# A change to a kernel

A Trainium2 kernel in raw Bass for eight cores. Each change is traced through the code before it is run; then its result is given, and at the end why.

## The inputs

From the reference program:

~~~python
kernel_name = 'mk_seq_preln_d1_jaxref_1024_9df861'
~~~

The reference program's inputs, by name, type and shape, before any split over the cores:

~~~text
L0_attn_x: float32 [4, 4096, 1024]
L0_attn_W_qkv: float32 [3072, 1024]
L0_attn_conv_w: float32 [3072, 1, 4]
L0_attn_W_z: float32 [1024, 1024]
L0_attn_W_b: float32 [16, 1024]
L0_attn_W_a: float32 [16, 1024]
L0_attn_dt_bias: float32 [16]
L0_attn_A_log: float32 [16]
L0_attn_W_out: float32 [1024, 1024]
L0_ffn_G1_R: float32 [1, 32, 4, 32]
L0_ffn_G2_R: float32 [4, 16, 1, 16]
L0_ffn_G1_I: float32 [1, 32, 4, 32]
L0_ffn_G2_I: float32 [4, 16, 1, 16]
L0_ffn_bias_real: float32 [512]
L0_ffn_bias_imag: float32 [512]
~~~

## The kernel

This version passes the check below. Parts that the changes do not touch are left out, as marked.

~~~python
import numpy as np
import contextlib
import concourse.bass as bass
import concourse.mybir as mybir
F32 = mybir.dt.float32
BF16 = mybir.dt.bfloat16
AF = mybir.ActivationFunctionType
ALU = mybir.AluOpType
H, HD, D, CDIM = 16, 64, 1024, 3072
TT = 512
SPLIT = 5
NCH = 4
MASKNEG = -57344.0
NW, ND, NP, NK = 5, 6, 7, 4
def host_prep(inputs):
    f = lambda k: np.asarray(inputs[k], np.float32)
    x = f("L0_attn_x")
    W_qkv, conv_w, W_z = f("L0_attn_W_qkv"), f("L0_attn_conv_w"), f("L0_attn_W_z")
    W_b, W_a, W_out = f("L0_attn_W_b"), f("L0_attn_W_a"), f("L0_attn_W_out")
    dtb, alog = f("L0_attn_dt_bias"), f("L0_attn_A_log")
    br, bi = f("L0_ffn_bias_real"), f("L0_ffn_bias_imag")
    wall = np.concatenate([W_qkv, W_z], 0)
    wcat = np.ascontiguousarray(
        wall.reshape(32, 128, 8, 128).transpose(0, 3, 2, 1).reshape(32, 128, 1024))
    wout = np.ascontiguousarray(
        W_out.T.reshape(8, 128, 1024).transpose(1, 0, 2).reshape(128, 8192))
    wab = np.ascontiguousarray(
        np.concatenate([W_a, W_b], 0).reshape(32, 8, 128).transpose(2, 1, 0).reshape(128, 256))
    cw = np.ascontiguousarray(
        conv_w[:, 0, :].reshape(24, 128, 4).transpose(1, 0, 2).reshape(128, 96))
    p = np.arange(128)
    r = p % 32
    isa = (r < 16).astype(np.float32)
    hh = r % 16
    prow = np.zeros((128, 2), np.float32)
    prow[:, 0] = np.where(isa > 0, dtb[hh], 0.0)
    prow[:, 1] = np.where(isa > 0, alog[hh], 0.0)
    sel = np.zeros((128, 128), np.float32)
    mask32 = np.zeros((128, 32), np.float32)
    for q in range(128):
        if r[q] < 16:
            par = r[q] % 2
            sel[q, par * 64:(par + 1) * 64] = 1.0
            mask32[q, (q // 32) * 8 + r[q] // 2] = 1.0
    bones = np.zeros((128, 8, 32), np.float32)
    bones32 = np.zeros((128, 8, 32), np.float32)
    for cc in range(8):
        for par in range(2):
            bones[par * 64:(par + 1) * 64, cc, 16 * (cc % 2) + par] = 1.0
            bones32[par * 64:(par + 1) * 64, cc, 2 * cc + par] = 1.0
    blk = np.tile(np.repeat(np.eye(64, dtype=np.float32), 2, axis=1), (1, 4))
    mrow = np.tile(np.where(np.arange(128)[None, :] < 2 * np.arange(64)[:, None],
                            np.float32(MASKNEG), np.float32(0.0)), (1, 16))
    ind16 = -np.repeat(np.eye(16, dtype=np.float32), 128, axis=1)
    def t1(G1):
        g = np.transpose(G1[0], (2, 1, 0)).reshape(4, 8, 4, 32)
        return np.repeat(g, 16, axis=1).transpose(1, 0, 2, 3).reshape(128, 512)
    def t2(G2):
        g = np.transpose(G2[:, :, 0, :], (2, 0, 1)).reshape(16, 64)
        return np.tile(g, (8, 1))
    common = dict(
        wcat=wcat, woutd=wout, wab=wab, cw=cw, prow=prow,
        sel=sel, mask32=mask32,
        bones=bones.reshape(128, 256), bonesq=(bones * 0.004096).reshape(128, 256),
        bones32=bones32.reshape(128, 256),
        i128=np.eye(128, dtype=np.float32),
        ind48=np.tile(ind16, (3, 1)),
        ones3=np.concatenate([np.ones((3, 512), np.float32), blk]),
        mrow=mrow,
        biasri=np.concatenate([br, bi]).reshape(1, 1024),
        t1r=t1(f("L0_ffn_G1_R")), t2r=t2(f("L0_ffn_G2_R")),
        t1i=t1(f("L0_ffn_G1_I")), t2i=t2(f("L0_ffn_G2_I")),
    )
    common = {k: np.ascontiguousarray(v, dtype=np.float32) for k, v in common.items()}
    in_maps = []
    for core in range(8):
# ... lines 77 to 82 left out
class Lane:
    def __init__(self, eng, name, sem):
        self.e = eng
        self.name = name
        self.h = sem
        self.v = 0
        self.seen = {}
    def mark(self, ins):
        ins.then_inc(self.h, 1)
        self.v += 1
        return (self, self.v)
    def need(self, *toks):
        for tok in toks:
            if tok is None:
                continue
            src, val = tok
            if val <= 0 or self.seen.get(src.name, 0) >= val:
                continue
            self.e.wait_ge(src.h, val)
            self.seen[src.name] = val
class Slot:
    def __init__(self, name, sem, begun):
        self.name = name
        self.h = sem
        self.v = 16 * begun
    def go(self, lane, out, in_):
        lane.e.dma_start(out=out, in_=in_).then_inc(self.h, 16)
        self.v += 16
        return (self, self.v)
    def gotr(self, lane, out, in_):
        lane.e.dma_start_transpose(out=out, in_=in_).then_inc(self.h, 16)
        self.v += 16
        return (self, self.v)
    @property
    def tok(self):
        return (self, self.v)
def build_program():
    nc = bass.Bass("TRN2", target_bir_lowering=False)
    es = contextlib.ExitStack()
    def din(name, shape):
        return nc.dram_tensor(name, list(shape), F32, kind="ExternalInput").ap()
    def dint(name, shape, dt):
        return nc.dram_tensor(name, list(shape), dt, kind="Internal").ap()
    d_x = din("x", [8 * TT, D])
    d_half = nc.dram_tensor("half", [1, 1], mybir.dt.int32, kind="ExternalInput").ap()
    d_w = din("wcat", [32, 128, 1024])
    d_wout = din("woutd", [128, 8192])
    d_wab = din("wab", [128, 256])
    d_cw = din("cw", [128, 96])
    d_prow = din("prow", [128, 2])
    d_sel = din("sel", [128, 128])
    d_mask32 = din("mask32", [128, 32])
    d_bones = din("bones", [128, 256])
    d_bonesq = din("bonesq", [128, 256])
    d_bones32 = din("bones32", [128, 256])
    d_i128 = din("i128", [128, 128])
    d_ind48 = din("ind48", [48, 2048])
    d_ones3 = din("ones3", [67, 512])
    d_mrow = din("mrow", [64, 2048])
    d_bias = din("biasri", [1, 1024])
    d_t1 = [din("t1r", [128, 512]), din("t1i", [128, 512])]
    d_t2 = [din("t2r", [128, 64]), din("t2i", [128, 64])]
    y = nc.dram_tensor("y", [SPLIT * TT, D], F32, kind="ExternalOutput").ap()
    wscr = dint("wscr", [32, 128, 1024], BF16)
    dscr = dint("dscr", [24, 128, 512], BF16)
    ascr = dint("ascr", [SPLIT, 4, 32, 3, 2, 128], BF16)
    escr = dint("escr", [SPLIT, 16, 4, 128], BF16)
    rscr = dint("rscr", [SPLIT * NCH, 2, 8, 128], F32)
    sb = lambda name, shape, dt=BF16: es.enter_context(nc.sbuf_tensor(name, shape, dt))[:]
    wout = sb("s_wout", [128, 8, 1024])
    wbig = sb("s_wbig", [128, 8, 1024])
    wr = [sb(f"s_w{i}", [128, 1024]) for i in range(NW)]
    dr = [sb(f"s_d{i}", [128, 512]) for i in range(ND)]
    lnxT = [sb(f"s_lnxT{i}", [128, 8, TT]) for i in range(2)]
    pre = sb("s_pre", [128, NP, 516])
    halo = sb("s_halo", [128, 24, 4])
    lhalo = sb("s_lhalo", [128, 8, 4])
    post = [sb(f"s_post{i}", [128, NCH, 24 * 128]) for i in range(2)]
    zT = sb("s_zT", [128, 8, TT])
    ksq = [sb(f"s_ksq{i}", [128, TT]) for i in range(NK)]
    qsq = sb("s_qsq", [128, 8, 128])
    eb = sb("s_eb", [128, 8, TT])
    xa = [sb(f"s_xa{i}", [128, D], F32) for i in range(2)]
    x2 = [sb(f"s_x2{i}", [128, D], F32) for i in range(3)]
    lnx = [sb(f"s_lnx{i}", [128, D]) for i in range(2)]
    ln2 = sb("s_ln2", [128, D])
    ln2T = [sb(f"s_ln2T{i}", [128, 8, 128]) for i in range(2)]
    vtok = sb("s_vtok", [128, 1024])
    ktil = sb("s_ktil", [128, 1024])
    dsb = sb("s_dsb", [128, 2048])
    o2 = dsb[:, 0:1024]
    og = sb("s_og", [128, 1024])
    gated = sb("s_gated", [128, 1024])
    rb = sb("s_rb", [128, 8, 128], F32)
    S_f = sb("s_S", [128, 512], F32)
    S_b = sb("s_Sb", [128, 512])
    ind51 = sb("s_ind51", [115, 2048])
    b3 = [sb(f"s_b3{i}", [115, TT]) for i in range(2)]
    gx = sb("s_gx", [128, 256], F32)
    gA = sb("s_gA", [128, 256], F32)
    gEK = gx[:, 0:128]
    gEA = sb("s_gEA", [128, 128])
    a3 = sb("s_a3", [128, 3, 256])
    ekT = [sb(f"s_ekT{i}", [128, 64], F32) for i in range(2)]
    gam = [sb(f"s_gam{i}", [128, 32], F32) for i in range(2)]
    gcol = sb("s_gcol", [128, 1], F32)
    rhs32 = sb("s_rhs32", [128, 32], F32)
    ssb = sb("s_ssb", [128, 128], F32)
    r32 = ssb
    bnA = [sb(f"s_bnA{i}", [128, 16], F32) for i in range(2)]
    bnB = [sb(f"s_bnB{i}", [128, 16], F32) for i in range(2)]
    wab = sb("s_wab", [128, 8, 32])
    cw = sb("s_cw", [128, 24, 4], F32)
    prow = sb("s_prow", [128, 4], F32)
    sel = sb("s_sel", [128, 128], F32)
    mask32 = sb("s_mask32", [128, 32], F32)
    bones = sb("s_bones", [128, 8, 32])
    bonesq = sb("s_bonesq", [128, 8, 32])
# ... lines 201 to 209 left out
    pRG = es.enter_context(nc.psum_tensor("pRG", [128, 2048], F32))[:]
    pR = [pRG[:, 512 * i:512 * i + 512] for i in range(3)]
    pG = pRG[:, 1536:2048]
    pA = es.enter_context(nc.psum_tensor("pA", [128, 1024], F32))[:]
    pB = es.enter_context(nc.psum_tensor("pB", [128, 1024], F32))[:]
    pAb = pA.bitcast(BF16)
    sems = {}
    def sem(name):
        if name not in sems:
            sems[name] = es.enter_context(nc.semaphore(name))
        return sems[name]
    def slots(name, n):
        return [Slot(f"{name}{i}", sem(f"{name}{i}"), f"{name}{i}" in begun) for i in range(n)]
    begun = set()
    def begin(eng, name, out, in_):
        eng.dma_start(out=out, in_=in_).then_inc(sem(name), 16)
        begun.add(name)
    def boot():
        begin(nc.sync, "qxa0", xa[0], d_x[0:128, :])
        begin(nc.gpsimd, "qc5", i128b, d_i128)
    def emit(NPRE, NOWN):
        NT = NPRE + NOWN
        P = Lane(nc.tensor, "mP", sem("mP"))
        V = Lane(nc.vector, "mV", sem("mV"))
        S = Lane(nc.scalar, "mS", sem("mS"))
        G = Lane(nc.gpsimd, "mG", sem("mG"))
        Y = Lane(nc.sync, "mY", sem("mY"))
        q_w, q_wc, q_ws = slots("qw", NW), slots("qwc", NW), slots("qws", NW)
        q_d, q_ds = slots("qd", ND), slots("qds", ND)
        q_xa, q_x2 = slots("qxa", 4), slots("qx2", 3)
        q_tr, q_tr2 = slots("qtr", 2), slots("qtq", 2)
        q_y, q_yl = slots("qy", 3), slots("qyl", 2)
        q_c = slots("qc", 22)
        q_a, q_e = slots("qa", 1)[0], slots("qe", 4)
        q_b3 = slots("qb", 3)
        q_i = slots("qi", 1)[0]
        q_eb = slots("qeb", 2)
        q_r = slots("qr", 2)
        q_rb = slots("qrb", 2)
        q_tv, q_tk = slots("qtv", 2), slots("qtk", 2)
        c_i = [6]
        def cload(lane, out, in_):
            c_i[0] += 1
            return q_c[c_i[0] - 1].go(lane, out, in_)
        def xrow(m):
            return d_x[m * 128:(m + 1) * 128, :]
        def xbuf(m):
            return x2[m - 2] if m in (2, 3) else xa[m % 2]
        xa_tok, norm_tok = {}, {}
        def x_load(m):
            if m >= 4 * NT or m in xa_tok:
                return
            Y.need(norm_tok.get(m - 4 if m in (4, 5) else m - 2))
            xa_tok[m] = q_xa[m if m in (2, 3) else m % 2].go(Y, xbuf(m), xrow(m))
        xa_tok[0] = q_xa[0].tok
        t_i128b = q_c[5].tok
        t_wab = q_c[0].go(G, wab.rearrange("p a b -> p (a b)"), d_wab)
        w0_tok = q_wc[0].go(G, wr[0], d_w[8])
        xa_tok[1] = q_xa[1].go(Y, xa[1], xrow(1))
        t_i128f = q_c[1].go(Y, i128f, d_i128)
        t_cw = q_c[2].go(Y, cw.rearrange("p a b -> p (a b)"), d_cw)
        xa_tok[2] = q_xa[2].go(Y, xbuf(2), xrow(2))
        t_prow = q_c[3].go(Y, prow[:, 0:2], d_prow)
        xa_tok[3] = q_xa[3].go(Y, xbuf(3), xrow(3))
        t_bones32 = q_c[4].go(G, bones32.rearrange("p a b -> p (a b)"), d_bones32)
        t_sel = cload(Y, sel, d_sel)
        t_mask32 = cload(Y, mask32, d_mask32)
        zero_reg = nc.gpsimd.to_reg(0.0)
        w_tok, d_tok = {}, {}
# ... lines 279 to 289 left out
        def cc_order(u):
            if u < NPRE:
                return list(range(8, 24))
            return list(range(8, 24)) + list(range(0, 8)) + list(range(24, 32))
# ... lines 294 to 310 left out
        def w_keep(i):
            if i not in w_tok:
                return
            u, cc = w_uses[i]
            if wscr_tok[cc] is None:
                Y.need(w_tok[i])
                wscr_tok[cc] = q_ws[i % NW].go(Y, wscr[cc], wr[i % NW])
# ... lines 318 to 336 left out
        def ln1_stats(m):
            if m >= 4 * NT:
                return
            bn = bnA[m % 2]
            V.need(xa_tok[m], norm_tok.get(m - 2))
            V.e.bn_stats(out=bn[:, 0:6], in_=xbuf(m)[:, 0:512])
            t = V.mark(V.e.bn_stats(out=bn[:, 6:12], in_=xbuf(m)[:, 512:1024]))
            V.need(t)
            st_tok[m] = V.mark(V.e.bn_aggr(out=bn[:, 12:14], in_=bn[:, 0:12]))
        def rstd(bn, tok):
            S.need(tok)
            t = S.mark(S.e.activation(out=bn[:, 14:15], in_=bn[:, 13:14], func=AF.Ln, bias=EPS5))
            S.need(t)
            return S.mark(S.e.activation(out=bn[:, 15:16], in_=bn[:, 14:15], func=AF.Exp,
                                         scale=-0.5))
        rs_tok = {}
        def ln1_rstd(m):
            if m < 4 * NT:
                rs_tok[m] = rstd(bnA[m % 2], st_tok[m])
        first_ps = {}
        def ln1_first(m):
            k, pb = first_ps[m]
            S.need(tr_tok[m])
            tr_tok[m] = ring_free[k] = S.mark(S.e.copy(
                out=lnxT[0][:, :, m * 128:(m + 1) * 128],
                in_=pb.rearrange("p (a b) -> p a b", a=8)))
        def ln1_norm(m):
            if m >= 4 * NT:
                return
            u, c = m // 4, m % 4
            bn = bnA[m % 2]
            V.need(rs_tok[m], tr_tok.get(m - 2))
            norm_tok[m] = V.mark(V.e.tensor_scalar(
                out=lnx[m % 2], in0=xbuf(m), scalar1=bn[:, 12:13], scalar2=bn[:, 15:16],
                op0=ALU.subtract, op1=ALU.mult))
            if m < 4:
                P.need(norm_tok[m], t_i128b)
                k, ps = ring()
                pb = ps.bitcast(BF16)
                for dc in range(8):
                    ins = P.e.transpose(out=pb[:, dc * 128:(dc + 1) * 128],
                                        in_=lnx[m % 2][:, dc * 128:(dc + 1) * 128],
                                        identity=i128b)
                tr_tok[m] = P.mark(ins)
                first_ps[m] = (k, pb)
                x_load(m + 4 if m < 2 else m + 2)
                return
            Y.need(norm_tok[m], stream_done.get(u - 2))
            tr_tok[m] = q_tr[m % 2].gotr(Y, lnxT[u % 2][:, :, c * 128:(c + 1) * 128], lnx[m % 2])
            x_load(m + 2)
        ring_free = [None, None, None]
        ring_i = [0]
        def ring():
            i = ring_i[0] % 3
            ring_i[0] += 1
            P.need(ring_free[i])
            return i, pR[i]
# ... lines 394 to 396 left out
        def spos(u, cc):
            return (cc - 8) % 24
        def own_halo(u, cc):
            return u == NPRE > 0 and cc < 8
        def halo_in(u, E):
            k = len([cc for cc in E if not own_halo(u, cc)])
            V.need(*[conv_tok[x] for x in pre_user if x is not None])
            if k:
                p0 = spos(u, E[0])
                V.need(halo_saved[0])
                halo_tok[u] = V.mark(V.e.tensor_copy(out=pre[:, 0:k, 0:3],
                                                     in_=halo[:, p0:p0 + k, 0:3]))
        def halo_out(u, E):
            p0, k = spos(u, E[0]), len(E)
            V.need(*[evac_tok[(u, cc)] for cc in E[-2:]], halo_tok[u])
            halo_saved[0] = V.mark(V.e.tensor_copy(out=halo[:, p0:p0 + k, 0:3],
                                                   in_=pre[:, 0:k, 512:515]))
        silu_tok, ksq_tok, k2_tok, z_tok = {}, {}, {}, {}
        att_done = {}
        og_tok = {}
# ... lines 417 to 486 left out
        def zproj(u, cc):
            i, k, ps, t = proj_mm(u, cc)
            proj_tok[(u, cc)] = t
            w_keep(i + 2)
            w_issue(i + NW)
            S.need(t, og_tok.get(4 * (u - 1 - NPRE) + 3))
            z_tok[(u, cc)] = ring_free[k] = S.mark(S.e.activation(
                out=zT[:, cc - 24, :], in_=ps, func=AF.Silu))
# ... lines 495 to 547 left out
        def gates_b3(u):
            if u < NPRE:
                return
            G.need(sA["st"], D_tok.get(4 * (u - 2 - NPRE) + 3))
            for s3 in range(3):
                q_b3[s3].go(G, b3[u % 2][16 * s3:16 * s3 + 16, :].rearrange(
                    "h (c t) -> h c t", c=4),
                    ascr[u - NPRE][:, 0:16, s3, 1, :].rearrange("c h t -> h c t"))
        def gates_d(u):
            S.need(gtok["At"], gtok.get("tr"), gtok.get("a3"))
            t_ek = S.mark(S.e.activation(out=gEK, in_=gA[:, 128:256], func=AF.Exp, scale=-1.0,
                                         bias=gA[:, 127:128]))
            S.need(gtok.get("rhs"))
            t_gc = S.mark(S.e.activation(out=gcol, in_=gA[:, 127:128], func=AF.Exp))
            if u >= NPRE:
                S.need(*[q.tok for q in q_e])
                t = S.mark(S.e.activation(out=gEA, in_=gA[:, 0:128], func=AF.Exp))
                G.need(t)
                for c in range(4):
                    q_e[c].go(G, escr[u - NPRE][:, c, :], gEA[32 * c:32 * c + 16, :])
                gtok["EA"] = t
            else:
                gtok["EA"] = t_gc
            V.need(t_gc, gtok.get("tr"), t_mask32)
            gtok["rhs"] = V.mark(V.e.tensor_scalar(out=rhs32, in0=mask32, scalar1=gcol,
                                                   scalar2=None, op0=ALU.mult))
            gtok["ek"] = t_ek
        def gates_e(u):
            P.need(gtok["ek"], gtok["rhs"], t_i128f, t_sel)
            P.e.transpose(out=pG[:, 384:512], in_=gEK, identity=i128f)
            t = gtok["tr"] = P.mark(P.e.matmul(pG[:, 0:32], sel, rhs32, start=True, stop=True))
            V.need(t)
            V.need(*ek_done.get(u - 2, ()))
            V.e.tensor_copy(out=ekT[u % 2].rearrange("p (c h) -> p c h", c=4),
                            in_=pG[:, 384:512].rearrange("p (c r) -> p c r", c=4)[:, :, 0:16])
            gate_free[0] = gtok["ekT"] = V.mark(V.e.tensor_copy(out=gam[u % 2], in_=pG[:, 0:32]))
            ek_tok[u] = gate_free[0]
        ek_tok, ek_done = {}, {}
        eb_tok = {}
        def eb_load(u):
            if u < NPRE:
                return
            G.need(*[q.tok for q in q_e])
            G.need(oT_tok.get(4 * (u - 1 - NPRE) + 3))
            toks = []
            for par in range(2):
                src = escr[u - NPRE].rearrange("h c t -> h (c t)")[par:16:2, :]
                toks.append(q_eb[par].go(G, eb[par * 64:(par + 1) * 64, :, :],
                                         src[None, :, :].broadcast_to([64, 8, TT])))
            eb_tok[u] = toks
        pair = {"A": (pA, [[]]), "B": (pB, [[]]), "C": (pRG[:, 0:1024], [[]]),
                "D": (pRG[:, 1024:2048], [[]])}
        psA_free, psB_free = pair["A"][1], pair["B"][1]
        N0 = 4 * (NOWN - 1)
        spare = lnxT[NT % 2].rearrange("p a b -> p (a b)")
        sets = {"v": (vtok, spare[:, 0:1024]), "k": (ktil, spare[:, 1024:2048]),
                "d": (dsb, spare[:, 2048:4096]), "og": (og, wr[0]), "ga": (gated, wr[1])}
        def buf(name, n):
            return sets[name][1 if n >= N0 and (n - N0) % 2 == 0 else 0]
        def old(toks, n):
            if n == N0:
                return stream_done[NT - 1]
            return toks.get(n - 1 if n < N0 else n - 2)
        D_tok, oT_tok = {}, {}
        i51_tok = {}
        tv, tk, tkr, P0_tok, P1_tok = {}, {}, {}, {}, {}
        exp_tok, Uo_tok = {}, {}
        U_tok, S_tok, Sb_tok, Sg_tok = {}, {}, {}, {}
        ss_tok, ssb_tok, r_tok, o2_tok = {}, {}, {}, {}
        gat_tok, out_tok, x2_tok, x2ld_tok, y_tok, yst_tok = {}, {}, {}, {}, {}, {}
        qt_tok, qsq_tok = {}, {}
        norm2_tok, l2_tok, l2st_tok, l2rs_tok, ffn_tok = {}, {}, {}, {}, {}
        def i51_load(n):
            if n >= 4 * NOWN:
                return
            u, c = NPRE + n // 4, n % 4
            G.need(sA["st"], D_tok.get(n - 1), None)
            i51_tok[n] = q_i.go(G, ind51[48:51, :].rearrange("s (h t) -> s h t", h=16),
                                ascr[u - NPRE][c, 0:16, :, 0, :].rearrange("h s t -> s h t"))
        def tvk(g):
            t, c = g // 4, g % 4
            n = g - 4 * NPRE
            if g >= 4 * NT:
                return
            free = stream_done[NT - 2] if n == N0 else Uo_tok.get(n - 1 if n < N0 else n - 2)
            sl = slice(c * 128, (c + 1) * 128)
            Y.need(silu_tok[(t, 23)], silu_tok[(t, 15)], free)
            tv[g] = q_tv[g % 2].gotr(Y, buf("v", n).rearrange("p (a b) -> p a b", a=8),
                                     post[t % 2][:, c, 16 * 128:24 * 128])
            tkr[g] = q_tk[g % 2].gotr(Y, buf("k", n).rearrange("p (a b) -> p a b", a=8),
                                      post[t % 2][:, c, 8 * 128:16 * 128])
        def kscale(g):
            t, c = g // 4, g % 4
            kk = buf("k", g - 4 * NPRE).rearrange("p (h w) -> p h w", w=64)
            V.need(tkr[g], ek_tok[t])
            tk[g] = V.mark(V.e.tensor_tensor(
                out=kk, in0=kk,
                in1=ekT[t % 2][:, 16 * c:16 * c + 16, None].broadcast_to([128, 16, 64]),
                op=ALU.mult))
            if c == 3:
                ek_done[t] = (tk[g],)
        def decay(n, h2):
            t, c = NPRE + n // 4, n % 4
            ps, fr = (pB, psB_free) if h2 == 0 else (pA, psA_free)
            P.need(*fr[0])
            P.need(i51_tok[n], *[q.tok for q in q_b3])
            P.need(late["ind"], late["mrow"], late["b30"], late["b31"])
            ih = ind51[:, h2 * 1024:(h2 + 1) * 1024].rearrange(
                "k (ql two c) -> k two ql c", ql=4, two=2, c=128)
            for par in range(2):
                pq = ps[:, par * 512:(par + 1) * 512]
                ins = P.e.matmul(pq, b3[t % 2][:, c * 128:(c + 1) * 128], ih[:, par, :, :],
                                 start=True, stop=True)
            tok = P.mark(ins)
            D_tok[n] = tok
            S.need(tok, old(oT_tok, n), old(ss_tok, n))
            dd = buf("d", n)[:, h2 * 1024:(h2 + 1) * 1024]
            fr[0] = [S.mark(S.e.activation(out=dd, in_=ps, func=AF.Exp))]
            G.need(fr[0][0])
            d3 = dd.rearrange("p (a b) -> p a b", a=8)
            exp_tok[(n, h2)] = G.mark(G.e.affine_select(
                out=d3, in_=d3, pattern=[[0, 8], [1, 128]], compare_op=ALU.is_ge, fill=zero_reg,
                base=0, channel_multiplier=-1))
        def qk(n, h2):
            t, c = NPRE + n // 4, n % 4
            ps, fr = (pB, psB_free) if h2 == 0 else (pA, psA_free)
            P.need(*fr[0])
            po = post[t % 2][:, c, :].rearrange("p (a b) -> p a b", b=128)
            P.need(silu_tok[(t, 7)])
            for ql in range(4):
                cc = h2 * 4 + ql
                for par in range(2):
                    rows = slice(par * 64, par * 64 + 64)
                    ins = P.e.matmul(ps[:, par * 512 + ql * 128:par * 512 + (ql + 1) * 128],
                                     po[rows, 8 + cc, :], po[rows, cc, :],
                                     start=True, stop=True, tile_position=(par * 64, 0))
            tok = P.mark(ins)
            V.need(tok, exp_tok[(n, h2)])
            dd = buf("d", n)[:, h2 * 1024:(h2 + 1) * 1024]
            (P0_tok, P1_tok)[h2][n] = V.mark(V.e.tensor_tensor(out=dd, in0=ps, in1=dd, op=ALU.mult))
            fr[0] = [V_last()]
        def V_last():
            return (V, V.v)
        def qtil(n):
            t, c = NPRE + n // 4, n % 4
            sl = slice(c * 128, (c + 1) * 128)
            q8 = post[t % 2][:, c, 0:1024].rearrange("p (a b) -> p a b", a=8)
            V.need(*eb_tok[t])
            V.need(silu_tok[(t, 7)])
            qt_tok[n] = V.mark(V.e.tensor_tensor(out=eb[:, :, sl], in0=q8,
                                                 in1=eb[:, :, sl], op=ALU.mult))
        def q_squares(n):
            t, c = NPRE + n // 4, n % 4
            S.need(silu_tok[(t, 7)], ss_tok.get(n - 1))
            qsq_tok[n] = S.mark(S.e.activation(
                out=qsq, in_=post[t % 2][:, c, 0:1024].rearrange("p (a b) -> p a b", a=8),
                func=AF.Square))
        def oT(n, pr="B"):
            t, c = NPRE + n // 4, n % 4
            g = 4 * t + c
            sl = slice(c * 128, (c + 1) * 128)
            ps, fr = pair[pr]
            P.need(*fr[0])
            o2 = buf("d", n)
            P.need(tv[g], P0_tok[n], qt_tok[n], Sb_tok.get(g - 1))
            halves = []
            for hb in range(2):
                if hb == 1:
                    P.need(P1_tok[n])
                for h in range(8 * hb, 8 * hb + 8):
                    cc, par = h // 2, h % 2
                    col = hb * 1024 + par * 512 + ((h % 8) // 2) * 128
                    P.e.matmul(ps[par * 64:par * 64 + 64, cc * 128:(cc + 1) * 128],
                               buf("v", n)[:, h * 64:(h + 1) * 64], o2[:, col:col + 128],
                               start=(h % 8 < 2), stop=False, tile_position=(0, par * 64))
                for h in range(8 * hb, 8 * hb + 8):
                    cc, par = h // 2, h % 2
                    rows = slice(par * 64, par * 64 + 64)
                    ins = P.e.matmul(ps[rows, cc * 128:(cc + 1) * 128],
                                     S_b[rows, cc * 64:(cc + 1) * 64], eb[rows, cc, sl],
                                     start=False, stop=(h % 8 >= 6),
                                     tile_position=(par * 64, par * 64))
                halves.append(P.mark(ins))
            oT_tok[n] = halves[1]
            V.need(z_tok[(t, 31)], old(gat_tok, n))
            for hb in range(2):
                hc = slice(hb * 512, hb * 512 + 512)
                S.need(halves[hb])
                o2_tok[n] = S.mark(S.e.activation(out=o2[:, hc], in_=ps[:, hc], func=AF.Square))
                V.need(o2_tok[n])
                og_tok[n] = V.mark(V.e.tensor_tensor(
                    out=buf("og", n)[:, hc].rearrange("p (a b) -> p a b", a=4),
                    in0=ps[:, hc].rearrange("p (a b) -> p a b", a=4),
                    in1=zT[:, 4 * hb:4 * hb + 4, sl], op=ALU.mult))
            fr[0] = [o2_tok[n], og_tok[n]]
            if c == 3:
                att_done[t] = (oT_tok[n], qt_tok[n], qsq_tok[n], tk[g])
        def state_decay(g):
            t, c = g // 4, g % 4
            G.need(S_tok.get(g - 1), Sb_tok.get(g - 1), ek_tok[t])
            gsl = gam[t % 2][:, 8 * c:8 * c + 8]
            S3 = S_f.rearrange("p (a b) -> p a b", a=8)
            Sg_tok[g] = G.mark(G.e.tensor_tensor(
                out=S3, in0=S3, in1=gsl[:, :, None].broadcast_to([128, 8, 64]), op=ALU.mult))
        def state(g, pr="A"):
            t, c = g // 4, g % 4
            n = g - 4 * NPRE
            ps, fr_ = pair[pr]
            P.need(*fr_[0])
            P.need(tv[g], tk[g])
            for h in range(16):
                cc, par = h // 2, h % 2
                ins = P.e.matmul(ps[par * 64:par * 64 + 64, cc * 64:(cc + 1) * 64],
                                 buf("k", n)[:, h * 64:(h + 1) * 64], buf("v", n)[:, h * 64:(h + 1) * 64],
                                 start=(h < 2), stop=(h >= 14), tile_position=(0, par * 64))
            U_tok[g] = Uo_tok[n] = P.mark(ins)
            if c == 3 and t < NPRE:
                att_done[t] = (U_tok[g],)
            if n >= 0:
                P.need(o2_tok[n], qsq_tok[n], t_bones, t_bonesq)
                for w_, o_ in ((bones, buf("d", n)[:, 0:1024].rearrange("p (a b) -> p a b", a=8)), (bonesq, qsq)):
                    for cc in (0, 2, 4, 6, 1, 3, 5, 7):
                        q0 = 32 * (cc // 2)
                        ins = P.e.matmul(ps[q0:q0 + 32, 512:640], w_[:, cc, :], o_[:, cc, :],
                                         start=(w_ is bones and cc % 2 == 0),
                                         stop=(w_ is bonesq and cc % 2 == 1),
                                         tile_position=(0, q0))
                ss_tok[n] = P.mark(ins)
            V.need(U_tok[g], Sg_tok[g])
            S_tok[g] = V.mark(V.e.tensor_tensor(out=S_f, in0=S_f, in1=ps[:, 0:512], op=ALU.add))
            fr = [S_tok[g]]
            if n >= 0:
                V.need(ss_tok[n], q_r[0].tok, q_r[1].tok)
                ssb_tok[n] = V.mark(V.e.tensor_copy(out=ssb, in_=ps[:, 512:640]))
                fr.append(ssb_tok[n])
            fr_[0] = fr
            if n >= -1:
                G.need(S_tok[g], oT_tok.get(n))
                Sb_tok[g] = G.mark(G.e.tensor_copy(out=S_b, in_=S_f))
            if c == 3:
                ek_done[t] = (*ek_done[t], Sg_tok[g])
        def r_act(n):
            S.need(ssb_tok[n])
            t = S.mark(S.e.activation(out=ssb, in_=ssb, func=AF.Ln, scale=1.0 / 64, bias=EPS11))
            S.need(t)
            r_tok[n] = S.mark(S.e.activation(out=r32, in_=ssb, func=AF.Exp, scale=-0.5))
            G.need(r_tok[n])
            for par in range(2):
                q_r[par].go(G, rscr[n, par], r32[par:128:16, :])
        def r_load(n):
            G.need(q_r[0].tok, q_r[1].tok, gat_tok.get(n - 1))
            for par in range(2):
                q_rb[par].go(G, rb[par * 64:(par + 1) * 64, :, :],
                             rscr[n, par][None, :, :].broadcast_to([64, 8, 128]))
        def gate_out(n):
            V.need(q_rb[0].tok, q_rb[1].tok, og_tok[n], old(out_tok, n))
            gat_tok[n] = V.mark(V.e.tensor_tensor(
                out=buf("ga", n).rearrange("p (a b) -> p a b", a=8),
                in0=buf("og", n).rearrange("p (a b) -> p a b", a=8), in1=rb, op=ALU.mult))
        def xr_load(n):
            if n >= 4 * NOWN:
                return
            Y.need(yst_tok.get(n - 3), ffnw[0])
            x2ld_tok[n] = q_x2[n % 3].go(Y, x2[n % 3], xrow(4 * NPRE + n))
        def outproj(n, pr="B"):
            ps, fr = pair[pr]
            P.need(*fr[0])
            P.need(gat_tok[n], late["wout"])
            for cc in range(8):
                for hf in range(2):
                    ins = P.e.matmul(ps[:, hf * 512:(hf + 1) * 512],
                                     buf("ga", n)[:, cc * 128:(cc + 1) * 128],
                                     wout[:, cc, hf * 512:(hf + 1) * 512],
                                     start=(cc == 0), stop=(cc == 7))
            out_tok[n] = P.mark(ins)
            V.need(out_tok[n], x2ld_tok[n])
            x2_tok[n] = V.mark(V.e.tensor_tensor(out=x2[n % 3], in0=ps, in1=x2[n % 3], op=ALU.add))
            fr[0] = [x2_tok[n]]
        def ln2_stats(n):
            bn = bnB[n % 2]
            V.need(x2_tok[n], norm2_tok.get(n - 2))
            V.e.bn_stats(out=bn[:, 0:6], in_=x2[n % 3][:, 0:512])
            t = V.mark(V.e.bn_stats(out=bn[:, 6:12], in_=x2[n % 3][:, 512:1024]))
            V.need(t)
            l2st_tok[n] = V.mark(V.e.bn_aggr(out=bn[:, 12:14], in_=bn[:, 0:12]))
        def ln2_rstd(n):
            l2rs_tok[n] = rstd(bnB[n % 2], l2st_tok[n])
        def ln2_norm(n):
            bn = bnB[n % 2]
            V.need(l2rs_tok[n], l2_tok.get(n - 1))
            t = norm2_tok[n] = V.mark(V.e.tensor_scalar(
                out=ln2, in0=x2[n % 3], scalar1=bn[:, 12:13], scalar2=bn[:, 15:16],
                op0=ALU.subtract, op1=ALU.mult))
            Y.need(t, ffn_tok.get(n - 2))
            l2_tok[n] = q_tr2[n % 2].gotr(Y, ln2T[n % 2], ln2)
        def ffn(n, pr="A"):
            ps, fr = pair[pr]
            P.need(*fr[0])
            P.need(late["bias"], late["ones"], l2_tok[n], ffnw[0])
            for hf in range(2):
                P.e.matmul(ps[:, hf * 512:(hf + 1) * 512], brow[:, 1024:1152],
                           brow[:, hf * 512:(hf + 1) * 512], start=True, stop=False)
            for dg in range(8):
                for hf in range(2):
                    ins = P.e.matmul(ps[:, hf * 512:(hf + 1) * 512], ln2T[n % 2][:, dg, :],
                                     wbig[:, dg, hf * 512:(hf + 1) * 512],
                                     start=False, stop=(dg == 7))
            ffn_tok[n] = P.mark(ins)
            V.need(ffn_tok[n])
            y_tok[n] = V.mark(V.e.tensor_tensor(out=x2[n % 3], in0=ps, in1=x2[n % 3],
                                                op=ALU.add))
            fr[0] = [y_tok[n]]
        def y_store(n):
            Y.need(y_tok[n])
            yst_tok[n] = q_y[n % 3].go(Y, y[n * 128:(n + 1) * 128, :], x2[n % 3])
        def out_last(n):
            ps, fr = pair["C"]
            P.need(*fr[0])
            P.need(gat_tok[n])
            bn = bnB[n % 2]
            for hf in range(2):
                hc = slice(hf * 512, hf * 512 + 512)
                for cc in range(8):
                    ins = P.e.matmul(ps[:, hc], buf("ga", n)[:, cc * 128:(cc + 1) * 128],
                                     wout[:, cc, hc], start=(cc == 0), stop=(cc == 7))
                V.need(P.mark(ins), x2ld_tok[n], norm2_tok.get(n - 2))
                t = V.mark(V.e.tensor_tensor(out=x2[n % 3][:, hc], in0=ps[:, hc],
                                             in1=x2[n % 3][:, hc], op=ALU.add))
                V.need(t)
                t = V.mark(V.e.bn_stats(out=bn[:, 6 * hf:6 * hf + 6], in_=x2[n % 3][:, hc]))
            V.need(t)
            t = rstd(bn, V.mark(V.e.bn_aggr(out=bn[:, 12:14], in_=bn[:, 0:12])))
            V.need(t, l2_tok.get(n - 1))
            t = norm2_tok[n] = V.mark(V.e.tensor_scalar(
                out=ln2, in0=x2[n % 3], scalar1=bn[:, 12:13], scalar2=bn[:, 15:16],
                op0=ALU.subtract, op1=ALU.mult))
            P.need(t, *psB_free[0])
            pb = pB[:, 0:512].bitcast(BF16)
            for dc in range(8):
                ins = P.e.transpose(out=pb[:, dc * 128:(dc + 1) * 128],
                                    in_=ln2[:, dc * 128:(dc + 1) * 128], identity=i128b)
            V.need(P.mark(ins), ffn_tok.get(n - 2))
            l2_tok[n] = V.mark(V.e.tensor_copy(
                out=ln2T[n % 2], in_=pb.rearrange("p (a b) -> p a b", a=8)))
        def ffn_last(n):
            ps, fr = pair["A"]
            P.need(*fr[0])
            P.need(late["bias"], late["ones"], l2_tok[n])
            for hf in range(2):
                hc = slice(hf * 512, hf * 512 + 512)
                P.e.matmul(ps[:, hc], brow[:, 1024:1152], brow[:, hc], start=True, stop=False)
                for dg in range(8):
                    ins = P.e.matmul(ps[:, hc], ln2T[n % 2][:, dg, :], wbig[:, dg, hc],
                                     start=False, stop=(dg == 7))
                V.need(P.mark(ins))
                t = V.mark(V.e.tensor_tensor(out=x2[n % 3][:, hc], in0=ps[:, hc],
                                             in1=x2[n % 3][:, hc], op=ALU.add))
                Y.need(t)
                q_yl[hf].go(Y, y[n * 128:(n + 1) * 128, hc], x2[n % 3][:, hc])
        def unfold():
# ... lines 908 to 911 left out
            for k in range(2):
                for rc in range(4):
# ... lines 914 to 932 left out
                    else:
                        V.e.tensor_copy(out=wbig[:, rc, 512:1024], in_=facc)
                        yield
                        t = V.mark(V.e.tensor_scalar(out=wbig[:, 4 + rc, 0:512], in0=facc,
                                                     scalar1=-1.0, scalar2=None, op0=ALU.mult))
                    yield
            ffnw[0] = t
        unfolding = [None]
        def uf(k):
            for _ in range(k):
                if unfolding[0] is not None and next(unfolding[0], "over") == "over":
                    unfolding[0] = None
        w_tok[0] = w0_tok
        wscr_tok[w_uses[0][1]] = None
        G.need(xa_tok[2])
        for i in range(1, NW):
            w_issue(i)
        t_bones = cload(G, bones.rearrange("p a b -> p (a b)"), d_bones)
        t_bonesq = cload(G, bonesq.rearrange("p a b -> p (a b)"), d_bonesq)
        w_keep(0)
        w_keep(1)
        late = {}
        ffnw = [None]
        ln1_stats(0)
# ... lines 957 to 975 left out
        t = S.mark(S.e.activation(out=prow[:, 3:4], in_=prow[:, 1:2], func=AF.Exp))
        V.need(t)
        t_coef = V.mark(V.e.tensor_scalar(out=prow[:, 2:3], in0=prow[:, 3:4], scalar1=-1.0,
                                          scalar2=None, op0=ALU.mult))
        E_own = [[8, 9, 10, 11, 12, 13, 14], [15, 16, 17, 18, 19, 20, 21],
                 [22, 23, 0, 1, 2, 3, 4], [5, 6, 7]]
        ZS = list(range(24, 32))
        def late_consts():
            late["ind"] = cload(G, ind51[0:48, :], d_ind48)
            late["mrow"] = cload(G, ind51[51:115, :], d_mrow)
            late["b30"] = cload(G, b3[0][48:115, :], d_ones3)
            late["b31"] = cload(G, b3[1][48:115, :], d_ones3)
            late["bias"] = cload(G, brow[:, 0:1024], d_bias)
            late["ones"] = cload(G, brow[:, 1024:1152], d_ones3[0:1, 0:128])
        RATE = 3 if NPRE == 0 else 1
        for t in range(-1, NT - 1):
            for s in range(NCH):
                u = t + 1
                g = 4 * t + s
                own = NPRE <= t < NT
                att = 0 <= t < NT
                n = g - 4 * NPRE
                m = 4 * (t + 2) + s
                if n - 2 >= 4 * NOWN:
                    continue
                streaming = u < NT
                if streaming:
                    E = E_own[s] if u >= NPRE else list(range(8 + 4 * s, 12 + 4 * s))
                    Z = ZS if (u >= NPRE and s == 3) else []
                else:
                    E, Z = [], []
                E0, E, C, Z = list(E), list(E), list(E), list(Z)
                def fe(k=1):
                    for _ in range(k):
                        if E:
                            j = len(E0) - len(E)
                            proj(u, E.pop(0), j)
                            uf(RATE)
                            if not E:
                                halo_out(u, E0)
                def fc(k=1):
                    for _ in range(k):
                        if C:
                            j = len(E0) - len(C)
                            conv(u, C.pop(0), j)
                def fz(k=1):
                    for _ in range(k):
                        if Z:
                            zproj(u, Z.pop(0))
                            uf(RATE)
                n1, n2 = n - 1, n - 2
                on1 = 0 <= n1 < 4 * NOWN
                on2 = 0 <= n2 < 4 * NOWN
                ln1_rstd(m)
                if on2:
                    ln2_rstd(n2)
                if on1:
                    r_act(n1)
                if streaming:
                    halo_in(u, E)
# ... lines 1036 to 1040 left out
                if streaming and s == 2:
                    gates_c(u)
                if on2:
                    ln2_norm(n2)
                fe(1)
                if own:
                    decay(n, 0)
                    qtil(n)
                fe(2)
                ln1_norm(m)
                if own:
                    decay(n, 1)
                if on1:
                    r_load(n1)
                if streaming and s == 2:
                    gates_d(u)
                fe(8)
                if att:
                    state_decay(g)
                if streaming and s == 3:
                    gates_b3(u)
                if own:
                    i51_load(n + 1) if s < 3 or not streaming else None
                    xr_load(n)
                if own:
                    qk(n, 0)
                fc(1)
                if own:
                    qk(n, 1)
                if att:
                    kscale(g)
                if on1:
                    gate_out(n1)
                fc(2)
                if streaming and s == 2:
                    gates_e(u)
                if own:
                    q_squares(n)
                    oT(n)
                fc(1 if own else 8)
                fz(1)
                if att:
                    state(g)
                if streaming and s == 3:
                    eb_load(u)
                    if u >= NPRE:
                        i51_load(4 * (u - NPRE))
                fc(2)
                fz(2)
                if on1:
                    outproj(n1)
                    ln2_stats(n1)
                fc(8)
                if att or (t == -1 and s == 3):
# ... lines 1095 to 1108 left out
                if t == max(NPRE - 3, -1) and s == 3:
                    late["wout"] = cload(G, wout.rearrange("p a b -> p (a b)"), d_wout)
                if t == NPRE - 2 and s == 3:
                    G.need(stream_done[NPRE - 1])
                    lhalo_tok[0] = G.mark(G.e.tensor_copy(
                        out=lhalo, in_=lnxT[(NPRE - 1) % 2][:, :, 508:512]))
        pair["C"][1][0] = [x for f in ring_free[0:2] for x in (f if isinstance(f, list) else [f])]
        f = ring_free[2]
        pair["D"][1][0] = [*(f if isinstance(f, list) else [f]), gate_free[0]]
        r_act(N0 - 1)
        ln2_rstd(N0 - 2)
        kscale(4 * NPRE + N0)
        ln2_norm(N0 - 2)
        r_load(N0 - 1)
        decay(N0, 0)
        qtil(N0)
        decay(N0, 1)
        q_squares(N0)
        i51_load(N0 + 1)
        qk(N0, 0)
        qk(N0, 1)
        tvk(4 * NPRE + N0 + 1)
        for n in range(N0, N0 + 4):
            g = n + 4 * NPRE
            more = n < N0 + 3
            if n > N0:
                r_load(n - 1)
            state_decay(g)
            oT(n, "C")
            state(g, "D")
            r_act(n)
            if n > N0:
                ln2_rstd(n - 2)
                ln2_norm(n - 2)
            gate_out(n - 1)
            if more:
                decay(n + 1, 0)
                decay(n + 1, 1)
                kscale(g + 1)
                qtil(n + 1)
                q_squares(n + 1)
                if n < N0 + 2:
                    i51_load(n + 2)
                    tvk(g + 2)
            xr_load(n)
            outproj(n - 1, "C")
            if more:
                qk(n + 1, 0)
                qk(n + 1, 1)
            ln2_stats(n - 1)
            ffn(n - 2, "D")
            y_store(n - 2)
        n = N0 + 3
        r_load(n)
        ln2_rstd(n - 1)
        ln2_norm(n - 1)
        gate_out(n)
        ffn(n - 1, "D")
        y_store(n - 1)
        out_last(n)
        ffn_last(n)
        for q in (q_w + q_wc + q_ws + q_d + q_ds + q_xa + q_x2 + q_tr + q_tr2 + q_y + q_yl + q_c + q_b3 + q_eb
                  + q_rb + q_e + q_tv + q_tk + q_r + [q_a, q_i]):
            if q.v > 0:
                Y.need(q.tok)
    for n_sem in ("mP", "mV", "mS", "mG", "mY"):
        sem(n_sem)
    es.enter_context(nc.Block())
    boot()
    half = nc.values_load(d_half, min_val=0, max_val=1,
                          skip_runtime_bounds_check_because="the launch gives 0 or 1")
    with nc.If(half < 1):
        emit(0, SPLIT)
    with nc.Else():
        emit(SPLIT, 8 - SPLIT)
    es.close()
    return nc
from concourse.bass_utils import run_bass_kernel_spmd
def kernel(**inputs):
    in_maps = host_prep(inputs)
    nc = build_program()
    res = run_bass_kernel_spmd(nc, in_maps, core_ids=list(range(8)))
    out = np.empty((4, 4096, 1024), np.float32)
    cut = SPLIT * TT
    for core in range(8):
        b, half = core // 2, core % 2
        if half == 0:
            out[b, 0:cut] = res.results[core]["y"]
        else:
            out[b, cut:] = res.results[core]["y"][0:4096 - cut]
    return out
~~~

## The check

Each version is built for the chip and then run in the instruction-level simulator with its race detector on. The run must end, and the outputs must be finite and agree with the reference within bounds. A version can fail by a data race, a semaphore race, a deadlock, NaN or inf, wrong values, a read of memory that it has not written, or a refusal by the build. The simulator fills memory that was never written with NaN and refuses most reads of bytes that still belong to an earlier tile.

## Change 1, to the kernel above

~~~diff
--- before.py
+++ after.py
@@ -48,6 +48,10 @@
         for par in range(2):
             bones[par * 64:(par + 1) * 64, cc, 16 * (cc % 2) + par] = 1.0
             bones32[par * 64:(par + 1) * 64, cc, 2 * cc + par] = 1.0
+    selr = np.zeros((128, 2, 128), np.float32)
+    for q in range(128):
+        if r[q] % 16 < 2:
+            selr[q, r[q] // 16, (r[q] % 2) * 64:(r[q] % 2) * 64 + 64] = 1.0
     blk = np.tile(np.repeat(np.eye(64, dtype=np.float32), 2, axis=1), (1, 4))
     mrow = np.tile(np.where(np.arange(128)[None, :] < 2 * np.arange(64)[:, None],
                             np.float32(MASKNEG), np.float32(0.0)), (1, 16))
@@ -60,7 +64,7 @@
         return np.tile(g, (8, 1))
     common = dict(
         wcat=wcat, woutd=wout, wab=wab, cw=cw, prow=prow,
-        sel=sel, mask32=mask32,
+        sel=sel, mask32=mask32, selr=selr.reshape(128, 256),
         bones=bones.reshape(128, 256), bonesq=(bones * 0.004096).reshape(128, 256),
         bones32=bones32.reshape(128, 256),
         i128=np.eye(128, dtype=np.float32),
@@ -131,6 +135,7 @@
     d_cw = din("cw", [128, 96])
     d_prow = din("prow", [128, 2])
     d_sel = din("sel", [128, 128])
+    d_selr = din("selr", [128, 256])
     d_mask32 = din("mask32", [128, 32])
     d_bones = din("bones", [128, 256])
     d_bonesq = din("bonesq", [128, 256])
@@ -147,7 +152,6 @@
     dscr = dint("dscr", [24, 128, 512], BF16)
     ascr = dint("ascr", [SPLIT, 4, 32, 3, 2, 128], BF16)
     escr = dint("escr", [SPLIT, 16, 4, 128], BF16)
-    rscr = dint("rscr", [SPLIT * NCH, 2, 8, 128], F32)
     sb = lambda name, shape, dt=BF16: es.enter_context(nc.sbuf_tensor(name, shape, dt))[:]
     wout = sb("s_wout", [128, 8, 1024])
     wbig = sb("s_wbig", [128, 8, 1024])
@@ -173,7 +177,7 @@
     o2 = dsb[:, 0:1024]
     og = sb("s_og", [128, 1024])
     gated = sb("s_gated", [128, 1024])
-    rb = sb("s_rb", [128, 8, 128], F32)
+    selr = sb("s_selr", [128, 2, 128], F32)
     S_f = sb("s_S", [128, 512], F32)
     S_b = sb("s_Sb", [128, 512])
     ind51 = sb("s_ind51", [115, 2048])
@@ -239,13 +243,11 @@
         q_xa, q_x2 = slots("qxa", 4), slots("qx2", 3)
         q_tr, q_tr2 = slots("qtr", 2), slots("qtq", 2)
         q_y, q_yl = slots("qy", 3), slots("qyl", 2)
-        q_c = slots("qc", 22)
+        q_c = slots("qc", 23)
         q_a, q_e = slots("qa", 1)[0], slots("qe", 4)
         q_b3 = slots("qb", 3)
         q_i = slots("qi", 1)[0]
         q_eb = slots("qeb", 2)
-        q_r = slots("qr", 2)
-        q_rb = slots("qrb", 2)
         q_tv, q_tk = slots("qtv", 2), slots("qtk", 2)
         c_i = [6]
         def cload(lane, out, in_):
@@ -613,7 +615,7 @@
         tv, tk, tkr, P0_tok, P1_tok = {}, {}, {}, {}, {}
         exp_tok, Uo_tok = {}, {}
         U_tok, S_tok, Sb_tok, Sg_tok = {}, {}, {}, {}
-        ss_tok, ssb_tok, r_tok, o2_tok = {}, {}, {}, {}
+        ss_tok, ssb_tok, r_tok, rb_tok, o2_tok = {}, {}, {}, {}, {}
         gat_tok, out_tok, x2_tok, x2ld_tok, y_tok, yst_tok = {}, {}, {}, {}, {}, {}
         qt_tok, qsq_tok = {}, {}
         norm2_tok, l2_tok, l2st_tok, l2rs_tok, ffn_tok = {}, {}, {}, {}, {}
@@ -702,7 +704,7 @@
             qsq_tok[n] = S.mark(S.e.activation(
                 out=qsq, in_=post[t % 2][:, c, 0:1024].rearrange("p (a b) -> p a b", a=8),
                 func=AF.Square))
-        def oT(n, pr="B"):
+        def oT(n, pr="B", between=None):
             t, c = NPRE + n // 4, n % 4
             g = 4 * t + c
             sl = slice(c * 128, (c + 1) * 128)
@@ -729,6 +731,8 @@
                                      tile_position=(par * 64, par * 64))
                 halves.append(P.mark(ins))
             oT_tok[n] = halves[1]
+            if between is not None:
+                between()
             V.need(z_tok[(t, 31)], old(gat_tok, n))
             for hb in range(2):
                 hc = slice(hb * 512, hb * 512 + 512)
@@ -777,7 +781,7 @@
             S_tok[g] = V.mark(V.e.tensor_tensor(out=S_f, in0=S_f, in1=ps[:, 0:512], op=ALU.add))
             fr = [S_tok[g]]
             if n >= 0:
-                V.need(ss_tok[n], q_r[0].tok, q_r[1].tok)
+                V.need(ss_tok[n], rb_tok.get(n - 1))
                 ssb_tok[n] = V.mark(V.e.tensor_copy(out=ssb, in_=ps[:, 512:640]))
                 fr.append(ssb_tok[n])
             fr_[0] = fr
@@ -791,19 +795,20 @@
             t = S.mark(S.e.activation(out=ssb, in_=ssb, func=AF.Ln, scale=1.0 / 64, bias=EPS11))
             S.need(t)
             r_tok[n] = S.mark(S.e.activation(out=r32, in_=ssb, func=AF.Exp, scale=-0.5))
-            G.need(r_tok[n])
-            for par in range(2):
-                q_r[par].go(G, rscr[n, par], r32[par:128:16, :])
-        def r_load(n):
-            G.need(q_r[0].tok, q_r[1].tok, gat_tok.get(n - 1))
-            for par in range(2):
-                q_rb[par].go(G, rb[par * 64:(par + 1) * 64, :, :],
-                             rscr[n, par][None, :, :].broadcast_to([64, 8, 128]))
-        def gate_out(n):
-            V.need(q_rb[0].tok, q_rb[1].tok, og_tok[n], old(out_tok, n))
+        def gate_out(n, pr="A"):
+            ps, fr = pair[pr]
+            P.need(*fr[0])
+            P.need(r_tok[n], late["selr"])
+            for cc in (0, 2, 4, 6, 1, 3, 5, 7):
+                rows = slice(32 * (cc // 2), 32 * (cc // 2) + 32)
+                ins = P.e.matmul(ps[:, cc * 128:(cc + 1) * 128], selr[rows, cc % 2, :],
+                                 r32[rows, :], start=True, stop=True,
+                                 tile_position=(32 * (cc // 2), 0))
+            rb_tok[n] = P.mark(ins)
+            V.need(rb_tok[n], og_tok[n], old(out_tok, n))
             gat_tok[n] = V.mark(V.e.tensor_tensor(
-                out=buf("ga", n).rearrange("p (a b) -> p a b", a=8),
-                in0=buf("og", n).rearrange("p (a b) -> p a b", a=8), in1=rb, op=ALU.mult))
+                out=buf("ga", n), in0=buf("og", n), in1=ps, op=ALU.mult))
+            fr[0] = [gat_tok[n]]
         def xr_load(n):
             if n >= 4 * NOWN:
                 return
@@ -985,6 +990,7 @@
             late["mrow"] = cload(G, ind51[51:115, :], d_mrow)
             late["b30"] = cload(G, b3[0][48:115, :], d_ones3)
             late["b31"] = cload(G, b3[1][48:115, :], d_ones3)
+            late["selr"] = cload(Y, selr.rearrange("p a b -> p (a b)"), d_selr)
             late["bias"] = cload(G, brow[:, 0:1024], d_bias)
             late["ones"] = cload(G, brow[:, 1024:1152], d_ones3[0:1, 0:128])
         RATE = 3 if NPRE == 0 else 1
@@ -1050,8 +1056,6 @@
                 ln1_norm(m)
                 if own:
                     decay(n, 1)
-                if on1:
-                    r_load(n1)
                 if streaming and s == 2:
                     gates_d(u)
                 fe(8)
@@ -1069,14 +1073,12 @@
                     qk(n, 1)
                 if att:
                     kscale(g)
-                if on1:
-                    gate_out(n1)
                 fc(2)
                 if streaming and s == 2:
                     gates_e(u)
                 if own:
                     q_squares(n)
-                    oT(n)
+                    oT(n, between=(lambda: gate_out(n1)) if on1 else None)
                 fc(1 if own else 8)
                 fz(1)
                 if att:
@@ -1119,7 +1121,6 @@
         ln2_rstd(N0 - 2)
         kscale(4 * NPRE + N0)
         ln2_norm(N0 - 2)
-        r_load(N0 - 1)
         decay(N0, 0)
         qtil(N0)
         decay(N0, 1)
@@ -1131,16 +1132,14 @@
         for n in range(N0, N0 + 4):
             g = n + 4 * NPRE
             more = n < N0 + 3
-            if n > N0:
-                r_load(n - 1)
             state_decay(g)
+            gate_out(n - 1, "B")
             oT(n, "C")
             state(g, "D")
             r_act(n)
             if n > N0:
                 ln2_rstd(n - 2)
                 ln2_norm(n - 2)
-            gate_out(n - 1)
             if more:
                 decay(n + 1, 0)
                 decay(n + 1, 1)
@@ -1159,16 +1158,15 @@
             ffn(n - 2, "D")
             y_store(n - 2)
         n = N0 + 3
-        r_load(n)
         ln2_rstd(n - 1)
         ln2_norm(n - 1)
-        gate_out(n)
+        gate_out(n, "B")
         ffn(n - 1, "D")
         y_store(n - 1)
         out_last(n)
         ffn_last(n)
         for q in (q_w + q_wc + q_ws + q_d + q_ds + q_xa + q_x2 + q_tr + q_tr2 + q_y + q_yl + q_c + q_b3 + q_eb
-                  + q_rb + q_e + q_tv + q_tk + q_r + [q_a, q_i]):
+                  + q_e + q_tv + q_tk + [q_a, q_i]):
             if q.v > 0:
                 Y.need(q.tok)
     for n_sem in ("mP", "mV", "mS", "mG", "mY"):
~~~

### Trace

1. The hunks, in order.
- Host: new constant `selr` [128, 2, 128], added to `common`; new input `d_selr`; DRAM scratch `rscr` removed.
- SBUF: `rb` (4096 B per partition) replaced by fp32 `selr` (1024 B).
- `q_c` goes from 22 to 23 slots; `q_r`, `q_rb` removed; `rb_tok` added.
- `oT` gains the hook `between`, called after its matmuls.
- `state`: the copy into `ssb` needs `rb_tok.get(n - 1)` instead of `q_r`.
- `r_act` loses its DMAs; `r_load` goes; `gate_out` issues eight fp32 matmuls into `pair[pr]`, then multiplies `og` by `ps`.
- `late["selr"]` is loaded on lane Y.
- Main loop: `gate_out(n1)` moves into `oT`, on pair "A".
- Tail: `gate_out(n - 1, "B")` moves ahead of `oT(n, "C")`; the last call uses "B"; the final wait list shrinks.

2. Does `selr` reproduce the old broadcast? The old `rb[par*64+p, cc, :]` was `r32` row `16*cc + par`. The new matmul for `cc` contracts rows q0..q0+31 with q0 = 32*(cc//2), and `selr[q, cc%2, par*64:par*64+64]` is 1 where `r[q] = 16*(cc%2) + par`. For cc=0 that is rows 0, 1; for cc=3, q0=32 gives rows 48, 49 = 16*3 + par; for cc=7, rows 112, 113. The indices agree, and output columns `cc*128` match the flat layout of `og`.

3. Are the unselected rows of `r32` finite? They now enter the product with weight 0, so a NaN there would spread. In `state`, each `ps[q0:q0 + 32, 512:640]` is written on all 32 rows by the `bones` matmuls, giving 0 on unselected rows. Ln of `0/64 + EPS11`, then Exp with scale -0.5, is finite for a positive `EPS11`, whose definition is left out. `ssb` is copied whole, so nothing unwritten is read.

4. Operand legality. Both operands are fp32 in SBUF, starting at partition q0, which equals the row in `tile_position=(32 * (cc // 2), 0)`; the output starts at partition 0, column tile 0. The Trainium skill, TensorE: Matmul & The Clock Gate, asks for exactly that match. Each output is 128 fp32 columns inside one bank. The Vector multiply has one PSUM input, `in1=ps`, which is allowed. SBUF shrinks by 3072 B.

5. Constant slots. `cload` starts at index 6; the printed calls are sel, mask32, bones, bonesq, six late constants and wout, plus calls that may be left out. One call and one slot are added. `P.need(r_tok[n], late["selr"])` orders the read after the load; the call of `late_consts` is left out.

6. Which row tiles write which bank in `gate_out`? `ps` is [128, 1024] fp32, two banks: columns 0..511 and 512..1023. The loop `for cc in (0, 2, 4, 6, 1, 3, 5, 7)` runs as follows.
- cc=0: row tile 0, columns 0..127, first bank.
- cc=2: row tile 32, columns 256..383, first bank.
- cc=4: row tile 64, columns 512..639, second bank.
- cc=6: row tile 96, columns 768..895, second bank.
- cc=1: row tile 0, first bank; cc=3: row tile 32, first bank.
- cc=5: row tile 64, second bank; cc=7: row tile 96, second bank.

`selr[rows, cc % 2, :]` has 128 columns, so every matmul writes all 128 partitions, all four quadrants. Thus cc=0 and cc=2 are back-to-back writes from different row tiles into the same bank and the same quadrants.

7. Does anything order them? The only waits, `P.need(*fr[0])` and `P.need(r_tok[n], late["selr"])`, stand before the loop, and the only mark, `rb_tok[n] = P.mark(ins)`, is on the last matmul. The TensorE page states that matmuls start and end in program order, but also that matmuls on distinct row groups run concurrently, a few ns apart, so they overlap. The Trainium skill, PSUM — Partial Sum Buffer, states that different row tiles may not access one bank at the same time, that software must synchronise them, and that two such writes of one tiling mode into one bank × quadrant raise the collision error at four or more fp32 columns; disjoint columns do not help. Here each writes 128 columns, and no semaphore lies between them.

8. Do the existing row-tiled matmuls show the pattern to be harmless? In `qk`, `tile_position=(par * 64, 0)` writes `ps[:, par * 512 + ql * 128:...]`, so row tile 0 stays in one bank and row tile 64 in the other. In `oT`, `tile_position=(par * 64, par * 64)` writes `ps[rows, ...]`, so the two row tiles share a bank but land in different quadrants. The order (0, 2, 4, 6, ...) comes from `state`, where `tile_position=(0, q0)` is column tiling on one row tile. None of them puts two row tiles on one bank × quadrant; the new loop does. It is first reached at `gate_out(0)`, inside `oT(1)`, on `pA`, in both branches.

9. Accumulation bits. Every matmul has `start=True, stop=True`; a later start clears bits only, and nothing accumulates, so the data of earlier columns stays.

10. Ownership of pair A in the main loop. On trip n, `qk(n, 1)` leaves `psA_free[0] = [V_last()]`; `gate_out(n1)` needs it and sets `fr[0] = [gat_tok[n]]`; `state(g)` on "A" needs that. `oT` bound its own `ps, fr` to "B" before the hook, so they are untouched. The `ffn` call of the main loop is left out.

11. Reuse of `og`, `gated`, `ssb`. At n=1, the hook marks `gat_tok[0]` before `V.need(z_tok[(t, 31)], old(gat_tok, n))`, so the overwrite of `og` follows its read. `gated` is guarded by `old(out_tok, n)`, and `outproj(n1)` still comes later on the trip. `state(n)` finds `rb_tok[n - 1]` set, because `oT(n)` precedes it; since `r_tok[n-1]` precedes those matmuls, the Scalar accesses of `ssb` are covered too. At n=0 there is no earlier user. The removed waits guarded only `rscr`, `rb` and the DMA read of `r32`.

12. Tail. With NOWN=5, N0=16: `r_act(15)` comes before the loop, `qk(16, 0)` sets `psB_free`, `gate_out(15, "B")` needs it, and `decay(17, 0)` needs `gat_tok[15]`. `oT(17)` needs `gat_tok[15]`, already set; `oT(19)` needs `gat_tok[17]`, set on trip 18. After the loop `gate_out(19, "B")` follows `r_act(19)`, and `out_last` has `P.need(t, *psB_free[0])`, now `gat_tok[19]`. All tokens are marked before they are needed in emission order, so no cycle appears.

13. Weighing. Indices, finiteness, slots and cross-engine tokens close. What remains open is steps 6 to 8: consecutive matmuls from row tiles 0 and 32, then 64 and 96, into one PSUM bank on all quadrants with no wait between them, present on every schedule from the first `gate_out`. The forecast is a data race in the form of a PSUM bank conflict on `pA`. A refusal of the fp32 row-tiled matmul at build ranks lower, and a pass needs the detector to treat TensorE queue order as sufficient across row tiles.

Verdict before the run: it fails with a data race (chance of passing: 22 in 100).

### Result

The version failed with a data race.

~~~text
PsumBankConflict: PSUM bank conflict (core 0): PE WRITE(pA) and the earlier PE WRITE(pA) both use PSUM bank 4, partitions 0-31, and nothing orders them: the earlier instruction is PE instruction #863 and engine PE is only synchronized with PE instructions through #822. PSUM collision: two Tensor Engine matmuls from different row tiles (stationary operands at SBUF partitions 0 and 32, tiling mode 32x128) write the same PSUM bank quadrant (partitions 0-127 and 0-127) without ordering. The PE array runs different row tiles of one tiling mode concurrently; on trn2 this is NRT error 1004 (PSUM_COLLISION) at 4 or more fp32 columns per matmul and silently wrong sums at 1-2 columns.
Prior Instruction I-2130 :  PE Matmult out=[dt.float32@pA_set:[[1024, 128], [1, 128]]] in=[dt.float32@s_ssb_set:[[128, 32], [1, 128]], dt.float32@s_selr_set:[[256, 32], [1, 128]]] start_tensor_calc=True stop_tensor_calc=True tile_size=(32, 128) tile_position=(0, 0) 
Current Instruction I-2131 :  PE Matmult out=[dt.float32@pA_set+256:[[1024, 128], [1, 128]]] in=[dt.float32@s_ssb_set+4096:[[128, 32], [1, 128]], dt.float32@s_selr_set+8192:[[256, 32], [1, 128]]] start_tensor_calc=True stop_tensor_calc=True tile_size=(32, 128) tile_position=(32, 0) 
~~~

## Trying a fix

Steps 6 to 8 of the trace found this fault. The message's PE writes I-2130 and I-2131 are `cc=0` and `cc=2`: row tiles 0 and 32, `pA` columns 0 and 256 of bank 4, with PE waits reaching only #822, before #863.

~~~diff
--- before.py
+++ after.py
@@ -800,5 +800,7 @@
             P.need(*fr[0])
             P.need(r_tok[n], late["selr"])
-            for cc in (0, 2, 4, 6, 1, 3, 5, 7):
+            for cc in (0, 1, 4, 5, 2, 3, 6, 7):
+                if cc == 2:
+                    P.need(P.mark(ins))
                 rows = slice(32 * (cc // 2), 32 * (cc // 2) + 32)
                 ins = P.e.matmul(ps[:, cc * 128:(cc + 1) * 128], selr[rows, cc % 2, :],
~~~

The first four matmuls use row tile 0 on the first bank and 64 on the second; the wait on their last completion precedes tiles 32 and 96. Each bank thus never has two unordered row tiles. Waits on `fr[0]` and `gat_tok[n]` bound both ends. The extra mark adds one to `mP`, tracked by the lane, and cannot cycle. Left-out callers and a hidden value or token error remain the risk, though the trace closed those in printed code. Chance of passing: 87 in 100.

The patched version passed the check.

The pass confirms the cause in the simulator, though the patched version was not run on a chip. The patch cures the fault and keeps the TensorE broadcast. It gives up the overlap of row tiles 0 and 64 with 32 and 96. One wait serves both banks, so `cc=2` also waits for `cc=5` in the other bank. Reordering and wait were not tested apart.

## Why change 1 failed

The rule that decides the case comes from the Trainium skill, PSUM — Partial Sum Buffer, and the message agrees with it: different row tiles of one tiling mode may not write one bank × quadrant unsynchronised, even on disjoint columns. On a chip, by that rule, the failing version would end with the collision error too.

Before the change `gate_out` issued no matmul: DMAs filled `rb`, and Vector multiplied by it from SBUF.

The trace in hindsight. Steps 6 and 7 decided it, naming the pair that was reported. In step 8, "None of them puts two row tiles on one bank × quadrant" holds only for row tiles of one tiling mode: in `oT`, `tile_position=(0, par * 64)` with 128 rows and `tile_position=(par * 64, par * 64)` with 64 rows both write partitions 64-127 of one bank at par=1. Their tiling modes differ, and the rule covers one mode. The first result settles both doubts of step 13: the build accepts the fp32 row-tiled matmul, and queue order across row tiles does not count as ordering. Steps 3, 5 and 10 touched left-out lines (`EPS11`, the `late_consts` call, the `ffn` call). The failing run said nothing about the values of steps 2 and 3; the pass of the patched version, which keeps those operands, bears them out within the bounds of the check.

To carry over. When a change adds matmuls whose `tile_position` rows differ, list the bank and output partitions of each one. Two row tiles of one tiling mode that share a bank × quadrant need a wait or an explicit drain between them, even on disjoint columns.
